# A change to a kernel

A Trainium2 kernel in Tile for eight cores. Each change is traced through the code before it is run; then its result is given, and at the end why.

## The inputs

From the reference program:

~~~python
kernel_name = 'mk_adj_resnorm_d2_adj_64_ac3c1c'
~~~

The reference program's inputs, by name, type and shape, before any split over the cores:

~~~text
x: bfloat16 [4096, 64]
adj: bfloat16 [4096, 4096]
L0_gnn_W1: bfloat16 [64, 64]
L0_gnn_wih1: bfloat16 [192, 64]
L0_gnn_whh1: bfloat16 [192, 64]
L0_gnn_bih1: bfloat16 [192]
L0_gnn_bhh1: bfloat16 [192]
L0_gnn_W2: bfloat16 [64, 64]
L0_gnn_wih2: bfloat16 [192, 64]
L0_gnn_whh2: bfloat16 [192, 64]
L0_gnn_bih2: bfloat16 [192]
L0_gnn_bhh2: bfloat16 [192]
L1_gnn_weight: bfloat16 [64, 64]
L1_gnn_bias: bfloat16 [64]
~~~

## The kernel

This version passes the check below.

~~~python
from concourse import mybir
import concourse.bass as bass
BF = mybir.dt.bfloat16
F32 = mybir.dt.float32
I16 = mybir.dt.int16
ALU = mybir.AluOpType
ACTF = mybir.ActivationFunctionType
GROUP = [list(range(8))]
W_SHIFT = float(2 ** 27)
EPS = 1e-5
def input_shard_spec():
    return {"adj": (("core_a", "core_b", "hbm"), None)}
def kernel(tc, ins, outs):
    nc = tc.nc
    ET = mybir.EngineType
    adj, x, out = ins["adj"], ins["x"], outs[0]
    with tc.sbuf_pool(name="cst", bufs=1) as cst, \
         tc.sbuf_pool(name="big", bufs=1) as big, \
         tc.sbuf_pool(name="wrk", bufs=2) as wrk, \
         tc.psum_pool(name="psw", bufs=3) as psw, \
         tc.psum_pool(name="psg", bufs=2) as psg, \
         tc.psum_pool(name="psr", bufs=2) as psr, \
         tc.psum_pool(name="psm", bufs=1) as psm, \
         tc.manual_schedule(engines={ET.PE, ET.DVE, ET.Activation, ET.Pool, ET.SP}):
        halves = [slice(0, 64), slice(64, 128)]
        qs = [slice(0, 128), slice(128, 256)]
        adjT = [big.tile([128, 4, 512], BF, name=f"adjT{g}") for g in range(8)]
        wT = [big.tile([128, 4, 512], I16, name=f"wT{g}") for g in range(8)]
        xn = {}
        xown = cst.tile([128, 4, 64], BF, name="xown")
        ident = cst.tile([128, 128], BF, name="ident")
        mw = cst.tile([128, 128], BF, name="mw")
        nw = cst.tile([128, 512], BF, name="nw")
        ones1 = cst.tile([1, 256], BF, name="ones1")
        epst = cst.tile([128, 1], F32, name="epst")
        nident = cst.tile([128, 128], BF, name="nident")
        cmat = cst.tile([64, 64], BF, name="cmat")
        bih = [cst.tile([1, 3, 64], BF, name=f"bih{l}") for l in range(2)]
        bhh = [cst.tile([1, 3, 64], BF, name=f"bhh{l}") for l in range(2)]
        brow = [cst.tile([1, 4, 2, 64], BF, name=f"brow{l}") for l in range(2)]
        wg = cst.tile([64, 64], BF, name="wg")
        obias = cst.tile([1, 64], BF, name="obias")
        wl = [cst.tile([64, 64], BF, name=f"Wn{l}") for l in range(2)]
        wih_n = [cst.tile([64, 3, 64], BF, name=f"wihn{l}") for l in range(2)]
        whh_n = [cst.tile([64, 3, 64], BF, name=f"whhn{l}") for l in range(2)]
        fih = [cst.tile([128, 3, 128], BF, name=f"fih{l}") for l in range(2)]
        whh = [cst.tile([128, 3, 128], BF, name=f"whh{l}") for l in range(2)]
        ry = cst.tile([128, 2, 128], BF, name="ry")
        xT = cst.tile([128, 256], BF, name="xT")
        h1T = cst.tile([128, 256], BF, name="h1T")
        hall = [big.tile([128, 8, 2, 64], BF, name=f"hall{q}") for q in range(2)]
        sall = [big.tile([128, 8, 2, 64], BF, name=f"sall{q}") for q in range(2)]
        gat = [big.tile([128, 8, 64], BF, name=f"gat{b}") for b in range(4)]
        def load_x(g):
            xn[g] = wrk.tile([128, 4, 64], BF, name="xn", bufs=3)
            nc.gpsimd.dma_start(out=xn[g][:], in_=x[512 * g:512 * g + 512, :].rearrange("(c p) f -> p c f", p=128))
        def g0(name, l):
            return ins[f"L0_gnn_{name}{l + 1}"]
        def load_bias(e, t, name, l):
            e.dma_start(out=t[l][:], in_=g0(name, l)[:].rearrange("(o k g) -> o k g", o=1, k=3))
        def load_adj(e, g):
            e.dma_start_transpose(out=adjT[g][:], in_=adj[:, 512 * g:512 * (g + 1)])
        def load_w(e, t, name, l):
            e.dma_start(out=t[l][:], in_=g0(name, l)[:, :].rearrange("(k g) d -> g k d", k=3))
        def w_gnn(e, l):
            e.dma_start(out=wl[l][:], in_=g0("W", l)[:, :])
            load_w(e, wih_n, "wih", l)
            load_w(e, whh_n, "whh", l)
        nc.scalar.preload_act_table(ACTF.Tanh)
        load_adj(nc.sync, 7)
        load_adj(nc.sync, 6)
        load_adj(nc.sync, 5)
        w_gnn(nc.scalar, 0)
        load_bias(nc.scalar, bih, "bih", 0)
        load_bias(nc.scalar, bhh, "bhh", 0)
        for g in (4, 3, 2, 1, 0):
            load_adj(nc.sync, g)
        load_x(7)
        nc.vector.memset(mw[:], -128.0)
        nc.vector.memset(ident[:], 0.0)
        nc.vector.memset(nw[:], -128.0)
        nc.vector.memset(ones1[:], 1.0)
        nc.vector.memset(epst[:], EPS)
        for t in (*fih, *whh, ry):
            nc.vector.memset(t[:], 0.0)
        nc.gpsimd.affine_select(out=mw[:], in_=mw[:], compare_op=ALU.is_gt, fill=0.0, base=0,
                                pattern=[[-1, 128]], channel_multiplier=1)
        nc.gpsimd.affine_select(out=mw[:], in_=mw[:], compare_op=ALU.not_equal, fill=12800.0, base=0,
                                pattern=[[-1, 128]], channel_multiplier=1)
        load_x(6)
        nc.gpsimd.affine_select(out=ident[:], in_=ident[:], compare_op=ALU.not_equal, fill=1.0, base=0,
                                pattern=[[-1, 128]], channel_multiplier=1)
        pid = nc.gpsimd.partition_id()
        nc.gpsimd.dma_start(out=xown[:], in_=x[bass.ds(pid * 512, 512), :].rearrange("(b p) f -> p b f", p=128))
        load_x(5)
        nc.gpsimd.tensor_scalar(nident[:], ident[:], -1.0, None, op0=ALU.mult)
        nc.gpsimd.tensor_scalar(cmat[:], ident[0:64, 0:64], -1.0 / 64, None, op0=ALU.add)
        def scale_whh(l):
            nc.gpsimd.tensor_scalar(whh_n[l][:, 2, :], whh_n[l][:, 2, :], 0.5, None, op0=ALU.mult)
        def load_late(g):
            if g >= 3:
                load_x(g - 3)
            if g == 7:
                nc.gpsimd.dma_start(out=wl[1][:], in_=g0("W", 1)[:, :])
            if g == 6:
                load_w(nc.gpsimd, wih_n, "wih", 1)
            if g == 5:
                load_w(nc.gpsimd, whh_n, "whh", 1)
                load_bias(nc.gpsimd, bih, "bih", 1)
            if g == 4:
                load_bias(nc.gpsimd, bhh, "bhh", 1)
                nc.gpsimd.dma_start(out=wg[:], in_=ins["L1_gnn_weight"][:, :])
            if g == 3:
                nc.gpsimd.dma_start(out=obias[:], in_=ins["L1_gnn_bias"][:].rearrange("(o g) -> o g", o=1))
                scale_whh(1)
                prep_bias(1)
                for s in halves:
                    nc.gpsimd.tensor_copy(ry[s, 1, s], cmat[:])
        def prep_bias(l):
            def dup(k0, k1):
                return brow[l][:, k0:k1, :, :]
            def two(ap):
                return ap.unsqueeze(2).to_broadcast([1, ap.shape[1], 2, 64])
            nc.gpsimd.tensor_tensor(dup(0, 2), two(bih[l][:, 0:2, :]), two(bhh[l][:, 0:2, :]), op=ALU.add)
            nc.gpsimd.tensor_scalar(dup(3, 4), two(bhh[l][:, 2:3, :]), 0.5, None, op0=ALU.mult)
            nc.gpsimd.tensor_tensor(dup(2, 3), two(bih[l][:, 2:3, :]), dup(3, 4), op=ALU.add)
        def prep_layer(l):
            wt_ps = psr.tile([64, 4, 64], BF, name="wt_ps", tag="r")
            nc.tensor.transpose(wt_ps[:, 0, :], wl[l][:], ident[0:64, 0:64])
            for k in range(3):
                nc.tensor.transpose(wt_ps[:, 1 + k, :], wih_n[l][:, k, :], ident[0:64, 0:64])
            wt = wrk.tile([64, 4, 64], BF, name="wt")
            nc.scalar.copy(wt[:], wt_ps[:])
            h_ps = psr.tile([128, 3, 64], BF, name="h_ps", tag="r")
            for s in halves:
                for k in range(3):
                    nc.tensor.transpose(h_ps[s, k, :], whh_n[l][:, k, :], ident[0:64, 0:64])
            for s in halves:
                nc.scalar.copy(whh[l][s, :, s], h_ps[s, :, :])
            yield
            f_ps = psr.tile([128, 3, 64], F32, name="f_ps", tag="r")
            for s in halves:
                nc.tensor.matmul(f_ps[s, :, :], wt[:, 0, :], wt[:, 1:4, :], start=True, stop=True)
            for s in halves:
                nc.scalar.copy(fih[l][s, :, s], f_ps[s, :, :])
            yield
        def prep_x():
            x_ps = psr.tile([128, 2, 128], BF, name="x_ps", tag="r")
            for b in range(4):
                nc.tensor.transpose(x_ps[halves[b // 2], b % 2, :], xown[:, b, :], ident[:])
            nc.scalar.copy(xT[:], x_ps[:].rearrange("p q i -> p (q i)"))
            yield
        def prep_ry():
            cw_ps = psr.tile([128, 64], F32, name="cw_ps", tag="r")
            for s in halves:
                nc.tensor.matmul(cw_ps[s, :], cmat[:], wg[:], start=True, stop=True)
            for s in halves:
                nc.scalar.activation(ry[s, 0, s], cw_ps[s, :], ACTF.Copy, scale=W_SHIFT)
            yield
        mask, runs = {}, {31: None}
        def w_mask(g):
            mask[g] = wrk.tile([128, 4, 512], BF, name="mask", bufs=3)
            nc.vector.tensor_scalar(mask[g][:], adjT[g][:], 0.0, None, op0=ALU.not_equal)
        def w_runs(hi, lo):
            for c in range(hi, lo - 1, -1):
                m = mask[c // 4][:, c % 4, :]
                if c == 31:
                    runs[30] = m
                elif c > 0:
                    r = wrk.tile([128, 512], BF, name="run", bufs=10)
                    for q in range(2):
                        nc.vector.tensor_tensor(r[:, 256 * q:256 * q + 256], runs[c][:, 256 * q:256 * q + 256], m[:, 256 * q:256 * q + 256], op=ALU.add)
                    runs[c - 1] = r[:]
        w_todo = list(range(31, -1, -1))
        w_open = []
        def w_mm(n, pool=None, tag="w"):
            for _ in range(n):
                c = w_todo.pop(0)
                pw = (pool or psw).tile([128, 512], F32, name="pw", tag=tag)
                nc.tensor.matmul(pw[:], mw[:], mask[c // 4][:, c % 4, :], start=True, stop=(runs[c] is None))
                if runs[c] is not None:
                    nc.tensor.matmul(pw[:], nw[:, 0:128], runs[c], start=False, stop=True)
                w_open.append((c, pw))
        def w_ev(engines):
            for e in engines:
                c, pw = w_open.pop(0)
                dst = wT[c // 4][:, c % 4, :]
                if e == "A":
                    nc.scalar.activation(dst, pw[:], ACTF.Relu)
                else:
                    nc.vector.tensor_scalar(dst, pw[:], 0.0, None, op0=ALU.max)
        def fill(n):
            for _ in range(n):
                w_mm(1)
                w_ev("A")
        def step(mp, lhs, c, first):
            for h in range(2):
                nc.tensor.matmul(mp[halves[h], :], lhs, adjT[c // 4][:, c % 4, 256 * h:256 * h + 256], start=first, stop=False,
                                 skip_group_check=True)
        def step_q(mp, lhs, c, q, last):
            for h in range(2):
                o = 256 * h + 128 * q
                nc.tensor.matmul(mp[halves[h], qs[q]], lhs, adjT[c // 4][:, c % 4, o:o + 128], start=False, stop=last,
                                 skip_group_check=True)
        hn, gp = [None, None], [None, None]
        def gates_u(l, uT):
            hn_ps = psr.tile([128, 256], F32, name="hn_ps", tag="r")
            nc.tensor.matmul(hn_ps[:], whh[l][:, 2, :], uT[:], start=True, stop=False)
            nc.tensor.matmul(hn_ps[:], brow[l][:, 3, :, :].rearrange("o a b -> o (a b)"), ones1[:], start=False, stop=True)
            hn[l] = cst.tile([128, 256], BF, name=f"hn{l}")
            nc.scalar.copy(hn[l][:], hn_ps[:])
            yield
            gp[l] = []
            for q in range(2):
                t = psg.tile([128, 3, 128], F32, name="gp", tag="g")
                for k in range(3):
                    nc.tensor.matmul(t[:, k, :], whh[l][:, k, :], uT[:, qs[q]], start=(k == 0), stop=False, skip_group_check=True)
                for k in range(3):
                    nc.tensor.matmul(t[:, k, :], brow[l][:, k, :, :].rearrange("o a b -> o (a b)"), ones1[:, 0:128], start=False, stop=False,
                                     skip_group_check=True)
                gp[l].append(t)
                yield
        def gru(l, mp, uT, hook):
            st = [{}, {}]
            g, hs = gp[l], hn[l]
            def tile(q, name):
                st[q][name] = t = wrk.tile([128, 128], BF, name=f"{name}{q}")
                return t[:]
            def act(q, k):
                nc.scalar.activation(tile(q, "rzn"[k]), g[q][:, k, :], ACTF.Tanh, scale=0.5 if k < 2 else 1.0)
            def th(q):
                nc.vector.tensor_tensor(tile(q, "th"), st[q]["r"][:], hs[:, qs[q]], op=ALU.mult)
                nc.tensor.matmul(g[q][:, 2, :], ident[:], st[q]["th"][:], start=False, stop=True, skip_group_check=True)
            def zpart(q):
                nza, z = tile(q, "nza"), st[q]["z"][:]
                nc.vector.tensor_scalar(nza, z, -0.5, -0.5, op0=ALU.mult, op1=ALU.add)
                nc.vector.tensor_scalar(tile(q, "zb"), z, -0.5, 0.5, op0=ALU.mult, op1=ALU.add)
                nc.vector.tensor_tensor(nza, nza, uT[:, qs[q]], op=ALU.mult)
                if l == 1:
                    nc.vector.tensor_tensor(tile(q, "xz"), xT[:, qs[q]], nza, op=ALU.subtract)
            def npart(q):
                v = tile(q, "v")
                nc.vector.tensor_tensor(v, st[q]["n"][:], st[q]["zb"][:], op=ALU.mult)
                if l == 1:
                    nc.vector.tensor_tensor(v, v, st[q]["nza"][:], op=ALU.max)
                rows = psr.tile([128, 128 if l == 0 else 256], F32, name="rows", tag="r")
                first, mat0, mat1 = ("nza", nident[:], ident[:]) if l == 0 else ("xz", ryf, ryf)
                nc.tensor.matmul(rows[:], st[q][first][:], mat0, start=True, stop=False)
                nc.tensor.matmul(rows[:], v, mat1, start=False, stop=True)
                st[q]["rows"] = rows
            for q in range(2):
                nc.vector.tensor_copy(tile(q, "a"), mp[:, qs[q]])
            for q in range(2):
                for k in range(3):
                    nc.tensor.matmul(g[q][:, k, :], fih[l][:, k, :], st[q]["a"][:], start=False, stop=(k < 2), skip_group_check=True)
            hook(0)
            act(0, 0)
            act(0, 1)
            th(0)
            act(1, 0)
            zpart(0)
            act(1, 1)
            th(1)
            act(0, 2)
            act(1, 2)
            if l == 1:
                nc.scalar.preload_act_table(ACTF.Sqrt)
            npart(0)
            hook(1)
            zpart(1)
            npart(1)
            hook(2)
            return st
        ryf = ry[:].rearrange("p a b -> p (a b)")
        mp1 = psm.tile([128, 256], F32, name="mp", tag="mp")
        warm = psr.tile([128, 512], F32, name="warm", tag="r")
        for _ in range(7):
            nc.tensor.matmul(warm[:], nw[:, 0:128], nw[:], start=True, stop=True)
        scale_whh(0)
        prep_bias(0)
        stages = []
        w_load = {7: 3, 6: 3, 5: 3, 4: 3, 3: 3, 2: 3, 1: 2, 0: 0}
        def stage(n=1):
            for _ in range(n):
                while stages and next(stages[0], "end") == "end":
                    stages.pop(0)
        for g in range(7, -1, -1):
            w_mask(g)
            if g > 0:
                for c in range(4 * g + 3, 4 * g - 1, -1):
                    step(mp1, xn[g][:, c % 4, :], c, c == 31)
                w_runs(4 * g + 3, 4 * g)
            else:
                for q in range(2):
                    for c in range(3, -1, -1):
                        step_q(mp1, xn[g][:, c % 4, :], c, q, c == 0)
            load_late(g)
            if g == 7:
                stages += [prep_layer(0)]
            if g == 5:
                stages += [prep_x(), gates_u(0, xT)]
            if g == 2:
                stages += [prep_layer(1), prep_ry()]
            for _ in range(w_load[g]):
                fill(1)
                stage()
        fin = [wrk.tile([128, 64], BF, name=f"fin{b}") for b in range(4)]
        with tc.collective(replica_groups=GROUP, shared_outs=[t[:] for t in (*hall, *sall, *gat)], sems=8) as cc:
            def send(dst, src, i, pat):
                inc = cc.remote_dma_broadcast_einops(dst[:], src[:], remote_sem=cc.sems[i], repeat=pat)
                cc.wait_inc(cc.sems[i], inc, acquire=[dst[:]])
            st = gru(0, mp1, xT, lambda i: w_mm(1))
            for q in range(2):
                snd = wrk.tile([128, 2, 64], BF, name=f"send1{q}")
                nc.scalar.activation(snd[:].rearrange("p h f -> p (h f)"), st[q]["rows"][:], ACTF.Relu)
                send(hall[q], snd, q, "R p h f -> S p R h f")
            for q in range(2):
                nc.vector.tensor_tensor(h1T[:, qs[q]], st[q]["v"][:], st[q]["nza"][:], op=ALU.subtract)
            nc.vector.tensor_scalar(h1T[:], h1T[:], 0.0, None, op0=ALU.max)
            w_ev("AAD")
            while stages:
                stage()
            stages += [gates_u(1, h1T)]
            w_runs(3, 1)
            for _ in range(3):
                fill(1)
                stage()
            stage(2)
            mp2 = psm.tile([128, 256], F32, name="mp", tag="mp")
            for r in range(8):
                for h in range(2):
                    step(mp2, hall[0][:, r, h, :], 4 * r + 2 * h, r + h == 0)
            for q in range(2):
                for r in range(8):
                    for h in range(2):
                        step_q(mp2, hall[1][:, r, h, :], 4 * r + 2 * h + 1, q, r + h == 8)
            x1 = [wrk.tile([128, 2, 64], BF, name=f"x1{q}") for q in range(2)]
            st = gru(1, mp2, h1T, lambda i: w_mm(1))
            w_mm(2, psg, "g")
            for q in range(2):
                yr = st[q]["rows"][:].rearrange("p (a h f) -> p a h f", a=2, h=2)
                bs = wrk.tile([128, 2, 6], F32, name="bs2")
                mv = wrk.tile([128, 2, 2], F32, name="mv2")
                for h in range(2):
                    nc.vector.bn_stats(bs[:, h, :], yr[:, 1, h, :])
                for h in range(2):
                    nc.vector.bn_aggr(mv[:, h, :], bs[:, h, :])
                rs = wrk.tile([128, 2], F32, name="rs")
                nc.scalar.activation(rs[:], mv[:, :, 1], ACTF.Sqrt, bias=epst[:])
                nc.vector.reciprocal(rs[:], rs[:])
                rsb = rs[:].unsqueeze(2).to_broadcast([128, 2, 64])
                snd = wrk.tile([128, 2, 64], BF, name=f"send2{q}")
                nc.vector.tensor_tensor(snd[:], yr[:, 0, :, :], rsb, op=ALU.mult)
                send(sall[q], snd, 2 + q, "R p h f -> S p R h f")
                nc.vector.tensor_tensor(x1[q][:], yr[:, 1, :, :], rsb, op=ALU.mult)
                w_ev("AA")
            fill(len(w_todo))
            w_ev("DA"[:len(w_open)])
            assert not w_open and not w_todo
            po = [psw.tile([128, 64], F32, name="po", tag="w") for b in range(3)] + [psm.tile([128, 64], F32, name="po", tag="mp")]
            for b in range(4):
                nc.tensor.matmul(po[b][:], ones1[:, 0:128], obias[:], start=True, stop=False)
            def l3(b, q):
                for r in range(8):
                    for h in range(2):
                        nc.tensor.matmul(po[b][:], wT[r][:, 2 * h + q, 128 * b:128 * b + 128].bitcast(BF), sall[q][:, r, h, :],
                                         start=False, stop=(q == 1 and r + h == 8))
            for b in range(4):
                l3(b, 0)
            for b in range(4):
                nc.tensor.matmul(po[b][:], ident[:], x1[b % 2][:, b // 2, :], start=False, stop=False)
            for b in range(4):
                l3(b, 1)
                bs = wrk.tile([128, 6], F32, name="bs")
                nc.vector.bn_stats(bs[:], po[b][:])
                mv = wrk.tile([128, 2], F32, name="mv")
                nc.vector.bn_aggr(mv[:], bs[:])
                rs1 = wrk.tile([128, 1], F32, name="rs1")
                nc.scalar.activation(rs1[:], mv[:, 1:2], ACTF.Sqrt, bias=epst[:])
                nc.vector.reciprocal(rs1[:], rs1[:])
                nc.vector.tensor_scalar(fin[b][:], po[b][:], mv[:, 0:1], rs1[:], op0=ALU.subtract, op1=ALU.mult)
                send(gat[b], fin[b], 4 + b, "R p f -> S p R f")
        ov = out[:, :].rearrange("(r b p) f -> b p r f", r=8, b=4)
        for b in range(4):
            (nc.sync if b % 2 == 0 else nc.scalar).dma_start(out=ov[b], in_=gat[b][:])
~~~

## The check

Each version is built for the chip and then run in the instruction-level simulator with its race detector on. The run must end, and the outputs must be finite and agree with the reference within bounds. A version can fail by a data race, a semaphore race, a deadlock, NaN or inf, wrong values, a read of memory that it has not written, or a refusal by the build. The simulator fills memory that was never written with NaN and refuses most reads of bytes that still belong to an earlier tile. Tile gives a tile its slot at its first write; tiles of one tag take their slots in the order in which the code first writes them, while other ready work may be reordered; a deadlock over slots is found when the kernel is built.

## Change 1, to the kernel above

~~~diff
--- before.py
+++ after.py
@@ -31,13 +31,17 @@
         ident = cst.tile([128, 128], BF, name="ident")
         mw = cst.tile([128, 128], BF, name="mw")
         nw = cst.tile([128, 512], BF, name="nw")
-        ones1 = cst.tile([1, 256], BF, name="ones1")
+        pat = cst.tile([3, 3, 256], BF, name="pat")
+        bsc = cst.tile([3, 1], F32, name="bsc")
+        mhalf = cst.tile([128, 2], F32, name="mhalf")
+        ones1 = cst.tile([1, 128], BF, name="ones1")
         epst = cst.tile([128, 1], F32, name="epst")
         nident = cst.tile([128, 128], BF, name="nident")
         cmat = cst.tile([64, 64], BF, name="cmat")
-        bih = [cst.tile([1, 3, 64], BF, name=f"bih{l}") for l in range(2)]
-        bhh = [cst.tile([1, 3, 64], BF, name=f"bhh{l}") for l in range(2)]
-        brow = [cst.tile([1, 4, 2, 64], BF, name=f"brow{l}") for l in range(2)]
+        bih = [cst.tile([3, 64], BF, name=f"bih{l}") for l in range(2)]
+        bhh = [cst.tile([3, 64], BF, name=f"bhh{l}") for l in range(2)]
+        bhs = [cst.tile([3, 2, 64], BF, name=f"bhs{l}") for l in range(2)]
+        brow = [cst.tile([3, 2, 64], BF, name=f"brow{l}") for l in range(2)]
         wg = cst.tile([64, 64], BF, name="wg")
         obias = cst.tile([1, 64], BF, name="obias")
         wl = [cst.tile([64, 64], BF, name=f"Wn{l}") for l in range(2)]
@@ -57,7 +61,7 @@
         def g0(name, l):
             return ins[f"L0_gnn_{name}{l + 1}"]
         def load_bias(e, t, name, l):
-            e.dma_start(out=t[l][:], in_=g0(name, l)[:].rearrange("(o k g) -> o k g", o=1, k=3))
+            e.dma_start(out=t[l][:], in_=g0(name, l)[:].rearrange("(k g) -> k g", k=3))
         def load_adj(e, g):
             e.dma_start_transpose(out=adjT[g][:], in_=adj[:, 512 * g:512 * (g + 1)])
         def load_w(e, t, name, l):
@@ -80,6 +84,9 @@
         nc.vector.memset(ident[:], 0.0)
         nc.vector.memset(nw[:], -128.0)
         nc.vector.memset(ones1[:], 1.0)
+        nc.vector.memset(mhalf[:], -0.5)
+        nc.vector.memset(pat[:], 1.0)
+        nc.vector.memset(bsc[:], 1.0)
         nc.vector.memset(epst[:], EPS)
         for t in (*fih, *whh, ry):
             nc.vector.memset(t[:], 0.0)
@@ -93,10 +100,14 @@
         pid = nc.gpsimd.partition_id()
         nc.gpsimd.dma_start(out=xown[:], in_=x[bass.ds(pid * 512, 512), :].rearrange("(b p) f -> p b f", p=128))
         load_x(5)
+        nc.gpsimd.affine_select(out=pat[:], in_=pat[:], compare_op=ALU.is_equal, fill=0.0, base=0,
+                                pattern=[[-1, 3], [0, 256]], channel_multiplier=1)
+        nc.gpsimd.affine_select(out=bsc[:], in_=bsc[:], compare_op=ALU.not_equal, fill=0.5, base=-2,
+                                pattern=[[0, 1]], channel_multiplier=1)
         nc.gpsimd.tensor_scalar(nident[:], ident[:], -1.0, None, op0=ALU.mult)
         nc.gpsimd.tensor_scalar(cmat[:], ident[0:64, 0:64], -1.0 / 64, None, op0=ALU.add)
         def scale_whh(l):
-            nc.gpsimd.tensor_scalar(whh_n[l][:, 2, :], whh_n[l][:, 2, :], 0.5, None, op0=ALU.mult)
+            nc.vector.tensor_scalar(whh_n[l][:, 2, :], whh_n[l][:, 2, :], 0.5, None, op0=ALU.mult)
         def load_late(g):
             if g >= 3:
                 load_x(g - 3)
@@ -112,18 +123,13 @@
                 nc.gpsimd.dma_start(out=wg[:], in_=ins["L1_gnn_weight"][:, :])
             if g == 3:
                 nc.gpsimd.dma_start(out=obias[:], in_=ins["L1_gnn_bias"][:].rearrange("(o g) -> o g", o=1))
-                scale_whh(1)
                 prep_bias(1)
                 for s in halves:
                     nc.gpsimd.tensor_copy(ry[s, 1, s], cmat[:])
         def prep_bias(l):
-            def dup(k0, k1):
-                return brow[l][:, k0:k1, :, :]
-            def two(ap):
-                return ap.unsqueeze(2).to_broadcast([1, ap.shape[1], 2, 64])
-            nc.gpsimd.tensor_tensor(dup(0, 2), two(bih[l][:, 0:2, :]), two(bhh[l][:, 0:2, :]), op=ALU.add)
-            nc.gpsimd.tensor_scalar(dup(3, 4), two(bhh[l][:, 2:3, :]), 0.5, None, op0=ALU.mult)
-            nc.gpsimd.tensor_tensor(dup(2, 3), two(bih[l][:, 2:3, :]), dup(3, 4), op=ALU.add)
+            two = bhh[l][:].unsqueeze(1).to_broadcast([3, 2, 64])
+            nc.gpsimd.tensor_scalar(bhs[l][:], two, bsc[:], None, op0=ALU.mult)
+            nc.gpsimd.tensor_tensor(brow[l][:], bih[l][:].unsqueeze(1).to_broadcast([3, 2, 64]), bhs[l][:], op=ALU.add)
         def prep_layer(l):
             wt_ps = psr.tile([64, 4, 64], BF, name="wt_ps", tag="r")
             nc.tensor.transpose(wt_ps[:, 0, :], wl[l][:], ident[0:64, 0:64])
@@ -159,7 +165,7 @@
             yield
         mask, runs = {}, {31: None}
         def w_mask(g):
-            mask[g] = wrk.tile([128, 4, 512], BF, name="mask", bufs=3)
+            mask[g] = wrk.tile([128, 4, 512], BF, name="mask", bufs=5)
             nc.vector.tensor_scalar(mask[g][:], adjT[g][:], 0.0, None, op0=ALU.not_equal)
         def w_runs(hi, lo):
             for c in range(hi, lo - 1, -1):
@@ -167,7 +173,7 @@
                 if c == 31:
                     runs[30] = m
                 elif c > 0:
-                    r = wrk.tile([128, 512], BF, name="run", bufs=10)
+                    r = wrk.tile([128, 512], BF, name="run", bufs=18)
                     for q in range(2):
                         nc.vector.tensor_tensor(r[:, 256 * q:256 * q + 256], runs[c][:, 256 * q:256 * q + 256], m[:, 256 * q:256 * q + 256], op=ALU.add)
                     runs[c - 1] = r[:]
@@ -206,7 +212,7 @@
         def gates_u(l, uT):
             hn_ps = psr.tile([128, 256], F32, name="hn_ps", tag="r")
             nc.tensor.matmul(hn_ps[:], whh[l][:, 2, :], uT[:], start=True, stop=False)
-            nc.tensor.matmul(hn_ps[:], brow[l][:, 3, :, :].rearrange("o a b -> o (a b)"), ones1[:], start=False, stop=True)
+            nc.tensor.matmul(hn_ps[:], bhs[l][:].rearrange("k a b -> k (a b)"), pat[:, 2, :], start=False, stop=True)
             hn[l] = cst.tile([128, 256], BF, name=f"hn{l}")
             nc.scalar.copy(hn[l][:], hn_ps[:])
             yield
@@ -215,9 +221,8 @@
                 t = psg.tile([128, 3, 128], F32, name="gp", tag="g")
                 for k in range(3):
                     nc.tensor.matmul(t[:, k, :], whh[l][:, k, :], uT[:, qs[q]], start=(k == 0), stop=False, skip_group_check=True)
-                for k in range(3):
-                    nc.tensor.matmul(t[:, k, :], brow[l][:, k, :, :].rearrange("o a b -> o (a b)"), ones1[:, 0:128], start=False, stop=False,
-                                     skip_group_check=True)
+                nc.tensor.matmul(t[:], brow[l][:].rearrange("k a b -> k (a b)"), pat[:, :, 0:128], start=False, stop=False,
+                                 skip_group_check=True)
                 gp[l].append(t)
                 yield
         def gru(l, mp, uT, hook):
@@ -263,8 +268,6 @@
             th(1)
             act(0, 2)
             act(1, 2)
-            if l == 1:
-                nc.scalar.preload_act_table(ACTF.Sqrt)
             npart(0)
             hook(1)
             zpart(1)
@@ -276,16 +279,19 @@
         warm = psr.tile([128, 512], F32, name="warm", tag="r")
         for _ in range(7):
             nc.tensor.matmul(warm[:], nw[:, 0:128], nw[:], start=True, stop=True)
-        scale_whh(0)
         prep_bias(0)
         stages = []
-        w_load = {7: 3, 6: 3, 5: 3, 4: 3, 3: 3, 2: 3, 1: 2, 0: 0}
+        w_load = {7: 4, 6: 4, 5: 3, 4: 2, 3: 2, 2: 2, 1: 0, 0: 0}
         def stage(n=1):
             for _ in range(n):
                 while stages and next(stages[0], "end") == "end":
                     stages.pop(0)
         for g in range(7, -1, -1):
             w_mask(g)
+            if g == 7:
+                scale_whh(0)
+            if g == 1:
+                scale_whh(1)
             if g > 0:
                 for c in range(4 * g + 3, 4 * g - 1, -1):
                     step(mp1, xn[g][:, c % 4, :], c, c == 31)
@@ -298,9 +304,9 @@
             if g == 7:
                 stages += [prep_layer(0)]
             if g == 5:
-                stages += [prep_x(), gates_u(0, xT)]
-            if g == 2:
-                stages += [prep_layer(1), prep_ry()]
+                stages += [prep_x()]
+            if g == 4:
+                stages += [gates_u(0, xT)]
             for _ in range(w_load[g]):
                 fill(1)
                 stage()
@@ -318,11 +324,10 @@
                 nc.vector.tensor_tensor(h1T[:, qs[q]], st[q]["v"][:], st[q]["nza"][:], op=ALU.subtract)
             nc.vector.tensor_scalar(h1T[:], h1T[:], 0.0, None, op0=ALU.max)
             w_ev("AAD")
-            while stages:
-                stage()
-            stages += [gates_u(1, h1T)]
+            stages += [prep_layer(1), prep_ry(), gates_u(1, h1T)]
             w_runs(3, 1)
-            for _ in range(3):
+            stage(3)
+            for _ in range(2):
                 fill(1)
                 stage()
             stage(2)
@@ -336,6 +341,7 @@
                         step_q(mp2, hall[1][:, r, h, :], 4 * r + 2 * h + 1, q, r + h == 8)
             x1 = [wrk.tile([128, 2, 64], BF, name=f"x1{q}") for q in range(2)]
             st = gru(1, mp2, h1T, lambda i: w_mm(1))
+            w_ev("AA")
             w_mm(2, psg, "g")
             for q in range(2):
                 yr = st[q]["rows"][:].rearrange("p (a h f) -> p a h f", a=2, h=2)
@@ -346,40 +352,49 @@
                 for h in range(2):
                     nc.vector.bn_aggr(mv[:, h, :], bs[:, h, :])
                 rs = wrk.tile([128, 2], F32, name="rs")
-                nc.scalar.activation(rs[:], mv[:, :, 1], ACTF.Sqrt, bias=epst[:])
-                nc.vector.reciprocal(rs[:], rs[:])
+                nc.vector.tensor_scalar(rs[:], mv[:, :, 1], EPS, None, op0=ALU.add)
+                nc.gpsimd.tensor_tensor(rs[:], rs[:], mhalf[:], op=ALU.pow)
                 rsb = rs[:].unsqueeze(2).to_broadcast([128, 2, 64])
                 snd = wrk.tile([128, 2, 64], BF, name=f"send2{q}")
                 nc.vector.tensor_tensor(snd[:], yr[:, 0, :, :], rsb, op=ALU.mult)
                 send(sall[q], snd, 2 + q, "R p h f -> S p R h f")
                 nc.vector.tensor_tensor(x1[q][:], yr[:, 1, :, :], rsb, op=ALU.mult)
-                w_ev("AA")
-            fill(len(w_todo))
-            w_ev("DA"[:len(w_open)])
-            assert not w_open and not w_todo
-            po = [psw.tile([128, 64], F32, name="po", tag="w") for b in range(3)] + [psm.tile([128, 64], F32, name="po", tag="mp")]
+                w_ev("AA" if q == 0 else "A")
+                w_mm(2 if q == 0 else 3)
+            w_ev("DAADA"[:len(w_open)])
+            nc.scalar.preload_act_table(ACTF.Sqrt)
+            assert not w_open and not w_todo, (w_open, w_todo)
+            po = [psg.tile([128, 64], F32, name="po", tag="g") for b in range(2)] + [psm.tile([128, 64], F32, name="po", tag="mp")]
+            po += [psw.tile([128, 64], F32, name="po", tag="w")]
             for b in range(4):
-                nc.tensor.matmul(po[b][:], ones1[:, 0:128], obias[:], start=True, stop=False)
+                nc.tensor.matmul(po[b][:], ones1[:], obias[:], start=True, stop=False)
             def l3(b, q):
-                for r in range(8):
+                for r in range(7, -1, -1):
                     for h in range(2):
                         nc.tensor.matmul(po[b][:], wT[r][:, 2 * h + q, 128 * b:128 * b + 128].bitcast(BF), sall[q][:, r, h, :],
-                                         start=False, stop=(q == 1 and r + h == 8))
+                                         start=False, stop=(q == 1 and r == 0 and h == 1))
             for b in range(4):
                 l3(b, 0)
             for b in range(4):
                 nc.tensor.matmul(po[b][:], ident[:], x1[b % 2][:, b // 2, :], start=False, stop=False)
+            fs = []
+            def finish(b):
+                mv, rs1 = fs[b]
+                nc.vector.reciprocal(rs1[:], rs1[:])
+                nc.vector.tensor_scalar(fin[b][:], po[b][:], mv[:, 0:1], rs1[:], op0=ALU.subtract, op1=ALU.mult)
+                send(gat[b], fin[b], 4 + b, "R p f -> S p R f")
             for b in range(4):
                 l3(b, 1)
                 bs = wrk.tile([128, 6], F32, name="bs")
                 nc.vector.bn_stats(bs[:], po[b][:])
-                mv = wrk.tile([128, 2], F32, name="mv")
+                mv = wrk.tile([128, 2], F32, name=f"mv{b}")
                 nc.vector.bn_aggr(mv[:], bs[:])
-                rs1 = wrk.tile([128, 1], F32, name="rs1")
+                rs1 = wrk.tile([128, 1], F32, name=f"rs1{b}")
                 nc.scalar.activation(rs1[:], mv[:, 1:2], ACTF.Sqrt, bias=epst[:])
-                nc.vector.reciprocal(rs1[:], rs1[:])
-                nc.vector.tensor_scalar(fin[b][:], po[b][:], mv[:, 0:1], rs1[:], op0=ALU.subtract, op1=ALU.mult)
-                send(gat[b], fin[b], 4 + b, "R p f -> S p R f")
+                fs.append((mv, rs1))
+                if b > 0:
+                    finish(b - 1)
+            finish(3)
         ov = out[:, :].rearrange("(r b p) f -> b p r f", r=8, b=4)
         for b in range(4):
             (nc.sync if b % 2 == 0 else nc.scalar).dma_start(out=ov[b], in_=gat[b][:])
~~~

### Trace

1. Hunks in order.
 - New `pat` [3,3,256], `bsc` [3,1], `mhalf` [128,2]; `ones1` shrinks to [1,128]; `bih`, `bhh`, `bhs`, `brow` now hold gate k on partition k.
 - `load_bias` loads "(k g) -> k g". New memsets on the Vector engine, two `affine_select` on Pool. `scale_whh` moves to the Vector engine, with new call places.
 - `prep_bias` is rewritten. `mask` goes from 3 to 5 slots, `run` from 10 to 18.
 - `gates_u` uses one bias matmul over 3 partitions. The Sqrt preload leaves `gru`.
 - `w_load` becomes 4,4,3,2,2,2,0,0; `stages` are appended elsewhere, and `prep_layer(1)`, `prep_ry` move after layer 1's sends.
 - Layer 2 uses `pow` on Pool; `w_mm`/`w_ev` counts change; `po` takes tags g, g, mp, w; `l3` runs r downwards; `finish` trails by one block.

2. Bias values. `pat` starts as ones; the select evaluates p - k and keeps 1 where it is zero, so pat[p,k,:] = 1 only for p = k. `bsc` evaluates p - 2, keeps 1 for p = 0,1 and fills 0.5 at p = 2. `bhs` is then bhh0, bhh1, 0.5·bhh2, and `brow` is bih + bhs, the three sums of the old code. In `hn_ps`, `bhs` [3,128] against `pat[:, 2, :]` picks row 2: 0.5·bhh2, the old `brow[3]`. In `gp`, `brow` against `pat[:, :, 0:128]` gives [128,3,128], row k in column block k; 384 columns are 1536 bytes, one bank. The values match.

3. Does that one matmul accumulate where it should? k=0 has `start=True`, which clears the bits over the bank; k=1,2 find clear bits and overwrite, which is what the Trainium skill's PSUM page describes. All 384 columns then have their bits set, so the bias adds. The later `fih` matmuls add too. Closed.

4. Who writes the new names before use? `pat`, `bsc`, `mhalf` and `ones1` are memset in full. `bih`/`bhh` of layer 0 come from the scalar queue's loads before `prep_bias(0)`; layer 1's come at g = 5 and 4, before `prep_bias(1)` at g = 3. `whh_n[1]` is loaded at g = 5, scaled at g = 1, transposed after the first collective. `whh_n[0]` is scaled at g = 7 before `prep_layer(0)` is appended. The remaining `ones1[:]` with `obias` needs 128 columns and has them.

5. Do all stages run, now that `while stages: stage()` is gone? At g=7, four calls: two yields of `prep_layer(0)`, then its end. At g=5: `prep_x` yields, then ends. At g=4: `gates_u(0)` yields after `hn`, then after gp q0. At g=3: gp q1, then end. So `gp[0]` has two tiles before `gru(0)`. After the sends, `stage(3)`: two yields of `prep_layer(1)`, then its end and `prep_ry` to its yield. The two calls with `fill`: `hn` of layer 1, then gp q0. `stage(2)`: gp q1, then the end. `gp[1]` is complete before `gru(1)`, and `ry` is filled before `rows` reads `ryf`.

6. Count of `w_todo`. The loop does 17: c = 31..15. Each exists in time: at g = 2 the last are 16 and 15, with masks 4 and 3 written and `runs[15]` made at g = 4. `gru(0)` takes 14,13,12, evacuated by "AAD". Two fills: 11,10. `gru(1)`: 9,8,7; "AA" evacuates 9,8. In psg: 6,5. q=0: "AA" evacuates 7,6, then 4,3 open. q=1: "A" evacuates 5, then 2,1,0 open. Open at the end are 4,3,2,1,0, five, and "DAADA" has five letters. The assert holds; `runs[2..0]` come from `w_runs(3, 1)` earlier.

7. Tag w has 3 slots, and c = 4,3,2,1,0 are opened before any of them is evacuated in code order. Is that a slot cycle? c=4 and c=3 take the slots of 9 and 8, c=2 that of 7. The matmul for c=1 waits until one of 4, 3 and 2 is released, 4 by the "D" of the last `w_ev`. That Vector instruction stands behind the q=1 statistics, `snd`, and `x1[1]`. Those need `rows` (issued on PE before), Pool's `pow`, and nothing that PE issues after c=1. c=0 waits for another of the slots to be released; 3 is evacuated on ScalarE, whose earlier entries (evacuation of 5) also need only earlier matmuls. Then 2 on ScalarE, 1 on the Vector engine, 0 on ScalarE each follow finished matmuls. PE stalls, but other engines proceed, so no cycle forms. A receive wait between the sends is met by other cores' sends, which likewise need no PE work after `rows`.

8. Other PSUM slots. The two psg tiles for 6,5 need both `gp[1]` released, last read by `act(1, 2)`, earlier. `po[0..1]` follow 6 and 5, both evacuated; `po[2]` follows `mp2`; `po[3]` takes a released slot of tag w. In tag r, the order rows, rows, `wt_ps`, `h_ps`, `f_ps`, `cw_ps`, `hn_ps` always waits on ScalarE reads that precede the ScalarE consumer of the new tile. Eight banks in all, as before.

9. SBUF slots. The sixth mask, g=2, needs mask 7, done at g=7; g=0 needs mask 5, whose c=20 is issued at g=4. runs[k] reuses runs[k+18]: runs[11] needs 29, runs[3] needs 21, runs[0] needs 18, all consumed before. Growth is 16 KiB on roughly 120 KiB; no limit is near.

10. Names: f"mv{b}" at b=2 is "mv2", also layer 2's name with [128,2,2]. Could bytes still be live? Both earlier tiles were last read before their `rs` computations; the third tile takes a released slot sized to the larger shape. Harmless. `mv{b}` and `rs1{b}` survive until `finish(b)`.

11. Layer 2 numerics: `rs` = var + EPS, then power -0.5, the old 1/sqrt(var + EPS); the base is positive, so no NaN. Operands are SBUF fp32 [128,2], legal memory for Pool, which reads no PSUM here; `yr` is read by the Vector engine only. The Trainium skill does not say whether Pool's tensor-tensor form accepts `pow`; nothing printed refuses it.

12. `l3` reversed: the closing flag falls at q=1, r=0, h=1, the last matmul; all 16 terms are still summed. `finish(b-1)` reads `po[b-1]` after its group ended, and `finish(3)` is called, so all four `gat` are sent. Sqrt is preloaded before its only remaining uses; the evacuations before it are Relu, which the Trainium skill's ScalarE page lists as filler in every set.

13. Weighing: no fault was met. The riskiest place is the five open tiles on three slots, closed by the "DAADA" evacuations depending only on already issued matmuls. The remaining doubt is the `pow` operand on Pool. The forecast is a pass.

Verdict before the run: it passes the check (chance of passing: 80 in 100).

### Result

The version passed the check.

## Why change 1 passed

A near version deadlocked:

~~~text
concourse.bass_interp.DeadlockException: Deadlock detected!
Tile run_512 (needed by I-513, InstTensorTensor from kernel.py::178) is waiting for a slot of tag 'run' (without tag= or offset=, a tile's tag is its name) of pool 'wrk' (bufs=10); all of that tag's slots are held by run_433, run_436, run_439, run_442, run_475, run_478, run_481, run_484, run_506, run_509.
If the tiles on a line above must be live at the same time, raise bufs= for their tag or give some of them another tag.
Core 0, ins I-514, InstTensorTensor from kernel.py::178 deadlocked waiting for instruction I-513, InstTensorTensor from kernel.py::178 to start in instruction I-514
[cut]
~~~

From that version to this one:

~~~diff
--- before.py
+++ after.py
@@ -166,5 +166,5 @@
         mask, runs = {}, {31: None}
         def w_mask(g):
-            mask[g] = wrk.tile([128, 4, 512], BF, name="mask", bufs=3)
+            mask[g] = wrk.tile([128, 4, 512], BF, name="mask", bufs=5)
             nc.vector.tensor_scalar(mask[g][:], adjT[g][:], 0.0, None, op0=ALU.not_equal)
         def w_runs(hi, lo):
@@ -174,5 +174,5 @@
                     runs[30] = m
                 elif c > 0:
-                    r = wrk.tile([128, 512], BF, name="run", bufs=10)
+                    r = wrk.tile([128, 512], BF, name="run", bufs=18)
                     for q in range(2):
                         nc.vector.tensor_tensor(r[:, 256 * q:256 * q + 256], runs[c][:, 256 * q:256 * q + 256], m[:, 256 * q:256 * q + 256], op=ALU.add)
~~~

The near version broke on the slower use of `w_todo`. The new `w_load` fills c = 31..15 (17 chunks) in the first loop, where the passing kernel filled 31..12 (20). `w_runs` still makes every run tile down to `runs[3]` there, so more of them stay live at once.

With `bufs=10`, `runs[4]` needs the slot of `runs[14]`. Its matmul comes only in `gru(0)`'s first hook, behind matmuls that need `nc.vector.tensor_copy(tile(q, "a"), mp[:, qs[q]])`. That copy stands behind the blocked add on the Vector queue. The message fits this: run_512 waits, and the ten holders fall into groups of 4, 4 and 2, by count `runs[14..11]`, `runs[10..7]` and `runs[6..5]`.

With `bufs=18`, `runs[4]` reuses 22 and `runs[0]` reuses 18, both filled by g = 3. `mask` needs its raise too, by count: with 3 slots, `mask[0]` needs that of `mask[3]`, whose c = 12 is read only in hook 2, while with 5 it needs that of `mask[5]`, done at g = 4 (3 with run at 18: not run). The old `w_load` protected both in the passing kernel: c = 14 was filled at g = 2 and c = 12 at g = 1.

The rule comes from the message and the check's text: a new tile waits until a slot of its tag is released.

The trace in hindsight. The forecast was right. Step 9 decided it: "runs[11] needs 29, runs[3] needs 21, runs[0] needs 18" recounts correctly, as do "g=2 needs mask 7" and "g=0 needs mask 5". Step 13 placed the greatest risk in the five open PSUM tiles; that count is sound, but the near version broke at the run slots that step 9 had closed. No step that bears on the verdict is false, but two sentences are inexact. Step 7 speaks of a receive wait between the sends, while `cc.wait_inc` here only announces a count and holds no engine: later accesses to the buffers in `acquire=` wait. Step 10 has the layer 2 `mv` tiles last read before their `rs` computations, while the last read is the first instruction of that computation, `nc.vector.tensor_scalar(rs[:], mv[:, :, 1], EPS, None, op0=ALU.add)`; it is still earlier than the third tile. Steps 11 and 13 left open whether Pool's tensor-tensor form takes `pow`; the pass settles that for the build and simulator, not for the chip.

To carry over. When a change fills fewer chunks per loop trip while still producing the same run and mask tiles, recount for each new tile whether the last reader of the slot it reuses is issued without needing work queued behind that tile's write.
